# A change to a kernel

A Trainium2 kernel in raw Bass. Each change is traced through the code before it is run; then its result is given, and at the end why.

## The inputs

From the reference program:

~~~python
kernel_name = 'mk_conv_preact_d2_conv_nchw64_704276'
_drawn_inputs = setup_inputs
def setup_inputs(seed: int = 0):
    np.random.seed(seed)
    _w = jnp.asarray
    def _rec_inputs():
        import jax
        import jax.numpy as jnp
        _gk = jax.random.key(seed)
        x = -7.109e-05 + 0.9999 * jax.random.normal(jax.random.fold_in(_gk, 1), (16, 64, 256, 256), jnp.float32)
        return x
    x = _rec_inputs()
    def _L0_conv_setup():
        import jax, jax.numpy as jnp
        import numpy as np
        B, C, H, W, K = (16, 64, 256, 256, 7)
        PAD = K // 2
        HID = C // 4
        key = jax.random.key(seed)
        k_x, k_w1, k_w2 = jax.random.split(key, 3)
        x = jax.random.normal(k_x, (B, C, H, W), dtype=jnp.float32)
        w1 = jax.random.normal(k_w1, (C, HID), dtype=jnp.float32) * (1.0 / np.sqrt(C))
        b1 = jnp.zeros((HID,), dtype=jnp.float32)
        w2 = jax.random.normal(k_w2, (HID, C * K * K), dtype=jnp.float32) * (1.0 / np.sqrt(HID))
        b2 = jnp.zeros((C * K * K,), dtype=jnp.float32)
        return {'x': x, 'w1': w1, 'b1': b1, 'w2': w2, 'b2': b2}
    _L0_conv_all = _L0_conv_setup()
    _L0_conv_in = {k: v for k, v in _L0_conv_all.items() if k in ('w1', 'b1', 'w2', 'b2', )}
    del _L0_conv_all
    def _L1_conv_setup():
        import jax, jax.numpy as jnp
        import numpy as np
        BLOCK = 8
        BIT = 8
        def _dct_mat(n=BLOCK):
            i = np.arange(n)
            k = np.arange(n)[:, None]
            D = np.cos(np.pi * (2 * i + 1) * k / (2 * n))
            s = np.full((n, 1), np.sqrt(2.0 / n))
            s[0, 0] = np.sqrt(1.0 / n)
            return jnp.asarray((D * s).astype(np.float32))
        key = jax.random.key(seed)
        k1, _ = jax.random.split(key)
        N, C, H, W = (16, 64, 256, 256)
        x = jax.random.normal(k1, (N, C, H, W), dtype=jnp.float32)
        q_table = jnp.ones((8, 8), dtype=jnp.float32)
        return {'x': x, 'q_table': q_table, 'is_encoder': 1}
    _L1_conv_all = _L1_conv_setup()
    _L1_conv_in = {k: v for k, v in _L1_conv_all.items() if k in ('q_table', )}
    del _L1_conv_all
    return {
        "x": x,
        "L0_conv_w1": _L0_conv_in["w1"],
        "L0_conv_b1": _L0_conv_in["b1"],
        "L0_conv_w2": _L0_conv_in["w2"],
        "L0_conv_b2": _L0_conv_in["b2"],
        "L1_conv_q_table": _L1_conv_in["q_table"],
    }
def setup_inputs(seed=0):
    import zlib
    import numpy as np
    out = dict(_drawn_inputs(seed))
    spreads = {'L0_conv_b1': (0.0, 0.1), 'L0_conv_b2': (0.0, 0.1), 'L1_conv_q_table': (1.0, 0.2)}
    factors = {'L0_conv_w1': 33.651}
    for name, (base, spread) in spreads.items():
        noise = np.random.default_rng([zlib.crc32(name.encode()), seed]).standard_normal(out[name].shape)
        drawn = base * np.exp(spread * noise) if base else spread * noise
        out[name] = jnp.asarray(drawn.astype(out[name].dtype))
    for name, factor in factors.items():
        out[name] = (out[name] * factor).astype(out[name].dtype)
    return out
~~~

## The kernel

This version passes the check below. Parts that the changes do not touch are left out, as marked.

~~~python
from contextlib import ExitStack
import numpy as np
import concourse.bass as bass
from concourse import mybir
F32 = mybir.dt.float32
I8 = mybir.dt.int8
I32 = mybir.dt.int32
ALU = mybir.AluOpType
ACT = mybir.ActivationFunctionType
B, C, H, W = 16, 64, 256, 256
TAPS, PAD, HID = 7, 3, 16
NQ = TAPS * TAPS
EPS = 1e-5
P = 128
NCH = B * C
PAIRS = NCH // 2
BLK = 32
NBLK = H // BLK
PB = 2 * NBLK
SH = 3
HALO0 = SH * BLK
KP = HALO0 + SH * 2 * PAD
STEPS = -(-TAPS // SH)
WP = W + 2 * PAD
SLOTS = BLK + 2 * PAD
JOBS = C // 2
JS = 4
SLICES = -(-STEPS * SLOTS // JS)
NSLOT = SLICES * JS
HW = H * W
NH = 2
IMG = NH * W
DEEP = 4
GROUPS = PAIRS // DEEP
BG = JOBS // DEEP
MLP_STEPS = 8
LEAD = 2 * JOBS + MLP_STEPS
def constants():
    sel = np.zeros((NSLOT, NQ, KP), np.float32)
    def partition(shift, row):
        if row < 0:
            return HALO0 + 2 * PAD * shift + row + PAD
        if row >= BLK:
            return HALO0 + 2 * PAD * shift + PAD + row - BLK
        return BLK * shift + row
    for t in range(STEPS):
        for slot in range(SLOTS):
            edge = "top" if slot < PAD else "bottom" if slot >= PAD + BLK else ""
            m = slot if edge == "top" else slot - 2 * PAD if edge else slot - PAD
            for dy in range(TAPS):
                row = m + dy - PAD
                if edge == "top" and row < 0:
                    row = -row
                if edge == "bottom" and row >= BLK:
                    row = 2 * (BLK - 1) - row
                for s in range(SH):
                    dx = SH * t + s
                    if dx < TAPS:
                        sel[t * SLOTS + slot, dy * TAPS + dx, partition(s, row)] += 1
    sel = sel.reshape(SLICES, JS, NQ, KP).transpose(0, 2, 1, 3).reshape(SLICES, NQ, JS * KP)
    i, k = np.arange(8), np.arange(8)[:, None]
    d = np.cos(np.pi * (2 * i + 1) * k / 16) * np.where(k == 0, np.sqrt(1 / 8), np.sqrt(2 / 8))
    dct = np.kron(np.eye(P // 8), d.astype(np.float32).T).astype(np.float32)
    cols = np.zeros((P, 4 + HID), np.float32)
    cols[:, 0] = np.where(np.arange(P) % 8 == 0, -8.0, 0.0)
    cols[NQ // 2, 1] = 1.0
    cols[:HID, 4:] = np.eye(HID)
    return {"c_sel": np.ascontiguousarray(sel), "c_dct": dct, "c_cols": cols}
def build(nc, x, w1, b1, w2, b2, q_table, c_sel, c_dct, c_cols, out):
    x_rows = x.rearrange("b c h w -> (b c h) w")
    out_rows = out.rearrange("b c h w -> (b c h) w")
    PR = 2 * H
    with ExitStack() as ctx:
        def sb(name, shape, dt=F32):
            return ctx.enter_context(nc.sbuf_tensor(name, shape, dt))
        def psum(name, shape):
            return ctx.enter_context(nc.psum_tensor(name, shape, F32))
        def sem(name):
            return ctx.enter_context(nc.semaphore(name))
        xb = [sb(f"xb{i}", [P, PB * WP]) for i in range(DEEP)]
        xb3 = [t[:, :].rearrange("p (j w) -> p j w", w=WP) for t in xb]
        bt = sb("bt", [P, 2 * C * NSLOT])
        bands = bt[:, :].rearrange("p (c s) -> p c s", s=NSLOT)
        stage = [sb(f"stage{i}", [P, 2, STEPS, 3, BLK]) for i in range(2)]
        sel = [sb(f"sel{i}", [NQ, JS * KP]) for i in range(2)]
        wjob = [sb(f"wjob{i}", [NQ, C]) for i in range(2)]
        v = [sb(f"v{i}", [P, 2, IMG]) for i in range(DEEP)]
        y = [sb(f"y{i}", [P, 2, IMG]) for i in range(2)]
        xq = [sb(f"xq{i}", [P, 2, IMG], I8) for i in range(2)]
        o = [sb(f"o{i}", [P, 2, IMG]) for i in range(2)]
        invq = sb("invq", [P, IMG])
        q8 = sb("q8", [P, 8])
        dct = sb("dct", [P, P])
        cols = sb("cols", [P, 4 + HID])
        kern = sb("kern", [NQ, 2 * C])
        c0 = sb("c0", [P, 4 * C])
        ones = sb("ones", [P, P])
        avg = sb("avg", [P, P])
        neg1 = sb("neg1", [NQ, P])
        xs = [sb(f"xs{i}", [P, 2 * IMG]) for i in range(DEEP)]
        st = sb("st", [P, C, 6])
# ... lines 102 to 110 left out
        logits, sig, kmean = (sb(n, [NQ, C]) for n in ("logits", "sig", "kmean"))
# ... lines 112 to 125 left out
        ps_band = psum("ps_band", [P, IMG])
        ps_small = psum("ps_small", [P, IMG])
        consts_in = sem("consts_in")
        params_in = sem("params_in")
        consts_set = sem("consts_set")
# ... lines 131 to 133 left out
        w2q_ready = sem("w2q_ready")
# ... lines 135 to 137 left out
        row_means_ready = sem("row_means_ready")
        means_product = sem("means_product")
        dev_chain = sem("dev_chain")
# ... lines 141 to 151 left out
        kernel_chain = sem("kernel_chain")
# ... lines 153 to 156 left out
        kernels_ready = sem("kernels_ready")
        pair_in = [sem(f"pair_in{i}") for i in range(DEEP)]
        sel_in = [sem(f"sel_in{i}") for i in range(2)]
        wjob_ready = sem("wjob_ready")
# ... lines 161 to 179 left out
        gmom_product = sem("gmom_product")
# ... lines 181 to 187 left out
        rstd1_done = sem("rstd1_done")
        def pair_n(i):
            return i + DEEP + 1
        def chan_n(i, ch):
            return 2 * (i + DEEP) + ch + 1
        def job_n(k):
            return k + 3
        block = ctx.enter_context(nc.Block())
        @block.sync
        def _(sp):
            sp.dma_start(dct[:, :], c_dct).then_inc(consts_in, 16)
            sp.dma_start(cols[:, :], c_cols).then_inc(consts_in, 16)
            for g in range(P // 8):
                sp.dma_start(q8[8 * g:8 * g + 8, :], q_table).then_inc(consts_in, 16)
            sp.dma_start(w2s, w2).then_inc(params_in, 16)
            sp.dma_start(w1b[:, :, :], w1.rearrange("(o c) h -> o c h", o=1).broadcast_to([NQ, C, HID]))\
              .then_inc(params_in, 16)
            sp.dma_start(b1b[:, :], b1.rearrange("(o h) -> o h", o=1).broadcast_to([NQ, HID])).then_inc(params_in, 16)
            with nc.allow_non_contiguous_dma(reason="a table of 3136 numbers, once"):
                sp.dma_start(b2s[:, :], b2.rearrange("(c q) -> q c", q=NQ)).then_inc(params_in, 16)
            def load_stat(j, buf):
                sp.wait_ge(stat_read, pair_n(j - DEEP))
                sp.dma_start(xs[buf][:, :].rearrange("p (u w) -> p u w", w=W),
                             x_rows[bass.ds(j * PR, PR), :].rearrange("(u p) w -> p u w", p=P))\
                  .then_inc(stat_in[buf], 16)
            def load_sel(k, par):
                sp.wait_ge(band_product, job_n(k - 2))
                sp.dma_start(sel[par][:, :], c_sel[bass.ds(k % JOBS % SLICES, 1), :, :].rearrange("o q n -> (o q) n"))\
                  .then_inc(sel_in[par], 16)
            def load_pair(i, buf):
                sp.wait_ge(conv_done, chan_n(i - DEEP, 1))
                to = slice(PAD, PAD + W)
                src = x_rows[bass.ds(i * PR, PR), :].rearrange("(j r) w -> r j w", r=BLK)
                sp.dma_start(xb3[buf][0:BLK, :, to], src).then_inc(pair_in[buf], 16)
                src = x_rows[bass.ds(i * PR + BLK - PAD, PR - BLK), :].rearrange("(j r) w -> r j w", r=BLK)
                sp.dma_start(xb3[buf][HALO0:HALO0 + PAD, 1:PB, to], src[0:PAD, :, :]).then_inc(pair_in[buf], 16)
                src = x_rows[bass.ds(i * PR + BLK, PR - BLK), :].rearrange("(j r) w -> r j w", r=BLK)
                sp.dma_start(xb3[buf][HALO0 + PAD:HALO0 + 2 * PAD, 0:PB - 1, to], src[0:PAD, :, :])\
                  .then_inc(pair_in[buf], 16)
            def shift_pair(i, buf):
                sp.wait_ge(padded, i + 1)
                for s in range(1, SH):
                    for rows, first in ((BLK, 0), (2 * PAD, HALO0)):
                        sp.dma_start(xb[buf][first + rows * s:first + rows * (s + 1), 0:PB * WP - s],
                                     xb[buf][first:first + rows, s:PB * WP]).then_inc(shifted[buf], 16)
            def store_pair(i, par):
                sp.wait_ge(o_ready, pair_n(i))
                sp.dma_start(out_rows[bass.ds(i * PR, PR), :].rearrange("(u p) w -> p u w", p=P),
                             o[par][:, :, :].rearrange("p c (u w) -> p (c u) w", w=W)).then_inc(out_sent[par], 16)
            def step(i, buf, stat=True, behind=True, pair=True, slices=True):
                if stat:
                    load_stat(i + LEAD + DEEP - 1, (buf - 1) % DEEP)
                shift_pair(i + 1, (buf + 1) % DEEP)
                if behind:
                    store_pair(i - 2, buf % 2)
                if pair:
                    load_pair(i + DEEP, buf)
                if slices:
                    load_sel(i + 2 + JOBS, buf % 2)
            with sp.Fori(0, LEAD // DEEP) as n:
                for k in range(DEEP):
                    load_stat(DEEP * n + k, k)
            for k in range(DEEP - 1):
                load_stat(LEAD + k, k)
            sp.wait_ge(xb_zeroed, DEEP)
            for k in range(DEEP):
                load_pair(k, k)
            for k in range(2):
                load_sel(JOBS + k, k)
            shift_pair(0, 0)
            stat_end, sel_end = PAIRS - LEAD - DEEP + 1, PAIRS - JOBS - 2
            for k in range(DEEP):
                step(k, k, behind=(k >= 2))
            with sp.Fori(1, stat_end // DEEP) as n:
                for k in range(DEEP):
                    step(DEEP * n + k, k)
# ... lines 264 to 279 left out
            for par in range(2):
                sp.wait_ge(out_sent[par], 16 * (PAIRS // 2 + 1))
        @block.gpsimd
        def _(pool):
            nc.gpsimd.memset(ones[:, :], 1.0).then_inc(consts_set, 1)
            nc.gpsimd.memset(avg[:, :], 1.0 / P).then_inc(consts_set, 1)
            nc.gpsimd.memset(neg1[:, :], -1.0).then_inc(consts_set, 1)
            pool.sem_inc(wjob_ready, 2)
            pool.sem_inc(staged, DEEP)
            pool.sem_inc(out_sent[0], 16)
            pool.sem_inc(out_sent[1], 16)
            for t in xb:
                nc.gpsimd.memset(t[:, :], 0.0).then_inc(xb_zeroed, 1)
            def copy_kernels(k, par):
                pool.wait_ge(kernels_ready, k // JOBS + 1)
                pool.wait_ge(band_product, job_n(k - 2))
                pool.sem_inc(waited_pool, 1)
                nc.gpsimd.tensor_copy(wjob[par][:, :], kern[:, bass.ds(k // JOBS % 2 * C, C)]).then_inc(wjob_ready, 1)
            def stage_bands(i, par):
                pool.wait_ge(conv_done, chan_n(i - 2, 1))
                pool.wait_ge(band_stored, (i // JOBS) * JOBS + (JOBS + 2))
                pool.sem_inc(waited_pool, 1)
                src = bands[0:KP, bass.ds((2 * i) % (2 * C), 2), 0:STEPS * SLOTS]\
                    .rearrange("p c (t s) -> p c t s", s=SLOTS)
                to = stage[par]
                for ch in range(2):
                    nc.gpsimd.tensor_copy(to[0:KP, ch, :, 0, 0:PAD], src[:, ch, :, 0:PAD])
                    nc.gpsimd.tensor_copy(to[0:KP, ch, :, 0, PAD:BLK], src[:, ch, :, 2 * PAD:PAD + BLK])
                    nc.gpsimd.tensor_copy(to[0:KP, ch, :, 1, :], src[:, ch, :, PAD:PAD + BLK])
                    nc.gpsimd.tensor_copy(to[0:KP, ch, :, 2, 0:BLK - PAD], src[:, ch, :, PAD:BLK])
                    last = nc.gpsimd.tensor_copy(to[0:KP, ch, :, 2, BLK - PAD:BLK], src[:, ch, :, PAD + BLK:SLOTS])
                last.then_inc(staged, 1)
            with pool.Fori(0, JOBS // 2) as n:
                for par in range(2):
                    copy_kernels(2 * n + par, par)
            with pool.Fori(0, (PAIRS - JOBS) // 2) as n:
                for par in range(2):
                    copy_kernels(2 * n + (par + JOBS), par)
                    stage_bands(2 * n + par, par)
            with pool.Fori((PAIRS - JOBS) // 2, PAIRS // 2) as n:
                for par in range(2):
                    stage_bands(2 * n + par, par)
        @block.tensor
        def _(pe):
            pe.sem_inc(conv_done, 2 * DEEP)
            pe.sem_inc(a_done, 2 * DEEP)
            pe.sem_inc(b_done, 2 * DEEP)
            pe.sem_inc(band_product, 2)
            pe.sem_inc(gmom_product, DEEP)
            pe.wait_ge(consts_set, 3)
            def mlp(b, part):
                if part == 1:
                    pe.wait_ge(row_means_ready, b + 1)
                    pe.matmul(ps_small[:, C:2 * C], avg[:, :], mp[:, :], start=True, stop=True)\
                      .then_inc(means_product, 1)
                if part == 2:
                    pe.wait_ge(deviations_ready, b + 1)
                    pe.matmul(ps_small[:, 2 * C:3 * C], ones[:, :], m2[:, :], start=True, stop=True)\
                      .then_inc(deviations_product, 1)
                if part == 6:
                    pe.wait_ge(kmean_ready, b + 1)
                    pe.matmul(ps_small[:, 3 * C:4 * C], neg1[:, :], kmean[:, :], start=True, stop=True)\
                      .then_inc(c0_product, 1)
            def band_job(k, par):
                pe.wait_ge(sel_in[par], (k // 2) * 16 + 16)
                pe.wait_ge(wjob_ready, job_n(k))
                pe.wait_ge(band_stored, job_n(k - 1))
                for s in range(JS):
                    last = pe.matmul(ps_band[0:KP, s * C:(s + 1) * C], sel[par][:, s * KP:(s + 1) * KP],
                                     wjob[par][:, :], start=True, stop=True)
                last.then_inc(band_product, 1)
            def conv(i, buf, ch):
                pe.wait_ge(v_ready, chan_n(i - 1, ch))
                order = [(1, (0, 1), 1), (2, (0, 1), 1), (0, (0,), 0), (3, (0,), 1), (0, (1,), 1), (3, (1,), 2)]
                for t in range(STEPS):
                    for c, us, kind in order:
                        j = ch * NBLK + c + 4 * us[0]
                        rhs = xb3[buf][0:KP, j:j + 4 * (len(us) - 1) + 1:4, SH * t:SH * t + W]
                        to = ps_conv[BLK * c:BLK * (c + 1), ch, us[0] * W:(us[-1] + 1) * W]
                        last = pe.matmul(to, stage[buf % 2][0:KP, ch, t, kind, :], rhs,
                                         start=(t == 0 and us[0] == 0), stop=(t == STEPS - 1),
                                         skip_group_check=True)
                last.then_inc(conv_done, 1)
            def dct_a(i, buf, ch):
                pe.wait_ge(v_ready, chan_n(i, ch))
                pe.wait_ge(y_ready, chan_n(i - 1, ch))
                for u in range(NH):
                    for wh in range(2):
                        src = v[buf][:, ch, u * W + wh * P:u * W + (wh + 1) * P]
                        to = ps_a[:, ch, (wh * NH + u) * P:(wh * NH + u + 1) * P]
                        last = pe.matmul(to, src, dct[:, :], start=True, stop=True)
                last.then_inc(a_done, 1)
            def dct_b(i, par, ch):
                pe.wait_ge(y_ready, chan_n(i, ch))
                pe.wait_ge(xq_ready, chan_n(i - 1, ch))
                for u in range(NH):
                    for wh in range(2):
                        src = y[par][:, ch, (wh * NH + u) * P:(wh * NH + u + 1) * P]
                        to = ps_b[:, ch, u * W + wh * P:u * W + (wh + 1) * P]
                        last = pe.matmul(to, src, dct[:, :], start=True, stop=True)
                last.then_inc(b_done, 1)
            def group_moments(i, par, kernels=None):
                pe.wait_ge(mom_ready, i + 1)
                pe.wait_ge(gmom_read, pair_n(i - 1))
                if kernels:
                    mlp(*kernels)
                pe.matmul(ps_small[:, 0:2], avg[:, :], mom[par][:, :], start=True, stop=True)\
                  .then_inc(gmom_product, 1)
            def step(i, buf, behind=True, jobs=True, kernels=None):
                pe.wait_ge(shifted[buf], i // DEEP * (16 * 2 * (SH - 1)) + 16 * 2 * (SH - 1))
                pe.wait_ge(staged, pair_n(i))
                conv(i, buf, 0)
                if behind:
                    group_moments(i - 1, 1 - buf % 2, kernels)
                if jobs:
                    band_job(i + JOBS, buf % 2)
                conv(i, buf, 1)
                if behind:
                    dct_pair(i - 1, (buf - 1) % DEEP)
            def dct_pair(i, buf):
                for ch in range(2):
                    dct_a(i, buf, ch)
                for ch in range(2):
                    dct_b(i, buf % 2, ch)
            pe.wait_ge(consts_in, 16 * (2 + P // 8))
            pe.wait_ge(params_in, 64)
            for c in range(C):
                last = pe.matmul(ps_conv[0:NQ, c // 32, (c % 32) * HID:(c % 32 + 1) * HID],
                                 w2s[:, c * NQ:(c + 1) * NQ], cols[0:HID, 4:4 + HID], start=True, stop=True)
            last.then_inc(w2q_product, 1)
            for part in range(MLP_STEPS):
                mlp(0, part)
            pe.wait_ge(w2q_ready, 1)
            with pe.Fori(0, JOBS // 2) as n:
                for par in range(2):
# ... lines 415 to 417 left out
            def mlp_steps(b):
                for s in range(MLP_STEPS):
                    step(JOBS * b + (JOBS - MLP_STEPS + s), s % DEEP, kernels=(b + 2, s))
# ... lines 421 to 426 left out
            with pe.Fori(1, B - 2) as b:
                with pe.Fori(0, BG - MLP_STEPS // DEEP) as g:
                    for k in range(DEEP):
                        step(JOBS * b + DEEP * g + k, k)
                mlp_steps(b)
            with pe.Fori((B - 2) * BG, (B - 1) * BG) as g:
                for k in range(DEEP):
                    step(DEEP * g + k, k)
            with pe.Fori((B - 1) * BG, GROUPS) as g:
                for k in range(DEEP):
                    step(DEEP * g + k, k, jobs=False)
            group_moments(PAIRS - 1, 1)
            dct_pair(PAIRS - 1, DEEP - 1)
        @block.scalar
        def _(act):
            act.sem_inc(v_ready, 2 * DEEP)
            act.sem_inc(y_ready, 2 * DEEP)
            act.sem_inc(band_stored, 2)
            def mlp(b, part):
                if part == 2:
                    act.wait_ge(gvar_ready, b + 1)
                    nc.scalar.activation(gstd[:, :], gvar[:, :], ACT.Sqrt).then_inc(gstd_ready, 1)
                if part == 3:
                    act.wait_ge(pre_ready, b + 1)
                    nc.scalar.activation(hidden[:, :], pre[:, :], ACT.Gelu).then_inc(hidden_ready, 1)
                if part == 4:
                    act.wait_ge(logits_ready, b + 1)
                    nc.scalar.activation(sig[:, :], logits[:, :], ACT.Sigmoid).then_inc(sig_ready, 1)
            def load_sel(k, par):
                act.wait_ge(band_product, job_n(k - 2))
                act.dma_start(sel[par][:, :], c_sel[bass.ds(k % JOBS % SLICES, 1), :, :].rearrange("o q n -> (o q) n"))\
                   .then_inc(sel_in[par], 16)
            def store_bands(k, guard):
                act.wait_ge(band_product, job_n(k))
                if guard is not None:
                    act.wait_ge(staged, pair_n(guard))
                to = bands[0:KP, bass.ds(((k // JOBS) % 2) * C, C), bass.ds(k % JOBS % SLICES * JS, JS)]
                nc.scalar.activation(to, ps_band[0:KP, 0:JS * C].rearrange("p (s c) -> p c s", c=C), ACT.Identity)\
                  .then_inc(band_stored, 1)
            def read_conv(i, buf, ch):
                act.wait_ge(conv_done, chan_n(i, ch))
                if ch == 0:
                    act.wait_ge(c0_ready, i // JOBS + 1)
                act.wait_ge(o_ready, pair_n(i - DEEP))
                nc.scalar.activation(v[buf][:, ch, :], ps_conv[:, ch, :], ACT.Identity,
                                     bias=c0[:, bass.ds((2 * i + ch) % (4 * C), 1)]).then_inc(v_ready, 1)
            def read_a(i, par, ch):
                act.wait_ge(a_done, chan_n(i, ch))
                act.wait_ge(b_done, chan_n(i - 2, ch))
                nc.scalar.activation(y[par][:, ch, :], ps_a[:, ch, :], ACT.Identity).then_inc(y_ready, 1)
            def sqrt(i, par):
                act.wait_ge(var1_ready, i + 1)
                nc.scalar.activation(std1[par][:, :], var1[par][:, :], ACT.Sqrt).then_inc(std1_ready, 1)
            def step(i, buf, behind=True, jobs=True, kernels=None):
                read_conv(i, buf, 0)
                if jobs:
                    store_bands(i + JOBS, i)
                read_conv(i, buf, 1)
                if behind:
                    sqrt(i - 1, 1 - buf % 2)
                    for ch in range(2):
                        read_a(i - 1, 1 - buf % 2, ch)
                if kernels:
                    mlp(*kernels)
            for k in range(2):
                load_sel(k, k)
            act.wait_ge(w2q_product, 1)
            nc.scalar.activation(w2q[:, :, :].rearrange("q c h -> q (c h)"),
                                 ps_conv[0:NQ, :, :].rearrange("q k n -> q (k n)"), ACT.Identity)\
              .then_inc(w2q_ready, 1)
            for part in range(MLP_STEPS):
                mlp(0, part)
# ... lines 499 to 506 left out
            def mlp_steps(b):
                for s in range(MLP_STEPS):
                    step(JOBS * b + (JOBS - MLP_STEPS + s), s % DEEP, kernels=(b + 2, s))
# ... lines 510 to 530 left out
        def _(dve):
# ... lines 532 to 536 left out
            pairs = lambda t: t[:, :].rearrange("p (g k) -> p g k", k=2)
            def chain(done, b, steps):
                def link(ins):
                    made.append(ins)
                    assert len(made) <= steps
                    ins.then_inc(done, 1)
                    dve.wait_ge(done, steps * b + len(made))
                made = []
                return link
            def stats(j, buf):
                dve.wait_ge(stat_in[buf], j // DEEP * 16 + 16)
                for ch in range(2):
                    last = v_.bn_stats(st[:, bass.ds(j % JOBS * 2 + ch, 1), :].rearrange("p o s -> p (o s)"),
                                       xs[buf][:, ch * IMG:(ch + 1) * IMG])
                last.then_inc(stat_read, 1)
            def mlp(b, part):
                if part == 0:
                    dve.wait_ge(stat_read, b * JOBS + (JOBS + DEEP))
                    mean_e, m2_e, mean_o, m2_o = (st[:, :, k] for k in (1, 2, 4, 5))
                    link = chain(mean_chain, b, 5)
# ... lines 557 to 560 left out
                    link(v_.tensor_tensor(mp[:, :], mean_e, mean_o, ALU.add))
                    v_.tensor_scalar(mp[:, :], mp[:, :], 0.5, None, ALU.mult).then_inc(row_means_ready, 1)
                if part == 1:
                    dve.wait_ge(means_product, b + 1)
# ... lines 565 to 582 left out
                if part == 3:
# ... lines 584 to 598 left out
                    link(v_.tensor_reduce(pre[:, :], by_unit, mybir.AxisListType.X, ALU.add))
                    v_.tensor_tensor(pre[:, :], pre[:, :], b1b[:, :], ALU.add).then_inc(pre_ready, 1)
                if part == 4:
                    dve.wait_ge(hidden_ready, b + 1)
                    link = chain(logit_chain, b, 2)
                    by_channel = prod[:, :].rearrange("q (c h) -> q c h", h=HID)
                    link(v_.tensor_tensor(by_channel, w2q[:, :, :],
                                          hidden[:, :].unsqueeze(1).broadcast_to([NQ, C, HID]), ALU.mult))
                    link(v_.tensor_reduce(logits[:, :], by_channel, mybir.AxisListType.X, ALU.add))
                    v_.tensor_tensor(logits[:, :], logits[:, :], b2s[:, :], ALU.add).then_inc(logits_ready, 1)
                if part == 5:
                    dve.wait_ge(sig_ready, b + 1)
                    link = chain(kernel_chain, b, 1)
                    link(v_.tensor_tensor(sig[:, :], sig[:, :], rstd[0:NQ, :], ALU.mult))
                    v_.tensor_tensor(kmean[:, :], sig[:, :], gmean[0:NQ, :], ALU.mult).then_inc(kmean_ready, 1)
                    v_.tensor_scalar(kern[:, bass.ds(b % 2 * C, C)], sig[:, :], cols[0:NQ, 1:2], None, ALU.add)\
                      .then_inc(kernels_ready, 1)
                if part == 6:
                    dve.wait_ge(c0_product, b + 1)
                    v_.tensor_copy(c0[:, bass.ds(b % 4 * C, C)], ps_small[:, 3 * C:4 * C]).then_inc(c0_ready, 1)
            def pad(i, buf):
                dve.wait_ge(pair_in[buf], i // DEEP * (16 * 3) + 16 * 3)
                for first, rows in ((0, BLK), (HALO0, 2 * PAD)):
                    t = xb3[buf][first:first + rows, :, :]
                    v_.tensor_copy(t[:, :, 0:PAD], t[:, :, 2 * PAD:PAD:-1])
                    last = v_.tensor_copy(t[:, :, PAD + W:WP], t[:, :, PAD + W - 2:W - 2:-1])
                last.then_inc(padded, 1)
            def moments(i, buf):
                par = buf % 2
                for ch in range(2):
                    dve.wait_ge(v_ready, chan_n(i, ch))
                    last = v_.bn_stats(bst[par][:, ch, :], v[buf][:, ch, :])
                last.then_inc(bst_done, 1)
                dve.wait_ge(bst_done, i + 1)
                dve.sem_inc(waited_dve, 1)
                v_.bn_aggr(mom[par][:, :], bst[par][:, :, :].rearrange("p c s -> p (c s)")).then_inc(aggr_done, 1)
                dve.wait_ge(aggr_done, i + 1)
                v_.scalar_tensor_tensor(mom[par][:, 1:2], mom[par][:, 0:1], mom[par][:, 0:1], mom[par][:, 1:2],
                                        ALU.mult, ALU.add).then_inc(mom_ready, 1)
            def variance(i, par):
                dve.wait_ge(gmom_product, pair_n(i))
                v_.tensor_copy(gmom[par][:, :], ps_small[:, 0:2]).then_inc(gmom_read, 1)
                dve.wait_ge(gmom_read, pair_n(i))
                v_.tensor_scalar(dcb[par][:, :], cols[:, 0:1], gmom[par][:, 0:1], None, ALU.mult)
                v_.scalar_tensor_tensor(nvar[par][:, :], gmom[par][:, 0:1], gmom[par][:, 0:1], gmom[par][:, 1:2],
                                        ALU.mult, ALU.subtract).then_inc(nvar_done, 1)
                dve.wait_ge(nvar_done, i + 1)
                v_.tensor_scalar(var1[par][:, :], nvar[par][:, :], -1.0, EPS, ALU.mult, ALU.add).then_inc(var1_ready, 1)
            def inverse_deviation(i, par):
                dve.wait_ge(std1_ready, i + 1)
                v_.reciprocal(r0[par][:, :], std1[par][:, :]).then_inc(r0_done, 1)
                dve.wait_ge(r0_done, i + 1)
                v_.scalar_tensor_tensor(nt[par][:, :], r0[par][:, :], r0[par][:, 0:1], var1[par][:, :],
                                        ALU.mult, ALU.mult).then_inc(nt1_done, 1)
                dve.wait_ge(nt1_done, i + 1)
                v_.tensor_scalar(nt[par][:, :], nt[par][:, :], -0.5, 1.5, ALU.mult, ALU.add).then_inc(nt2_done, 1)
                dve.wait_ge(nt2_done, i + 1)
                v_.tensor_tensor(rstd1[par][:, :], r0[par][:, :], nt[par][:, :], ALU.mult).then_inc(rstd1_done, 1)
            def quantize(i, par):
                for ch in range(2):
                    dve.wait_ge(b_done, chan_n(i, ch))
                    dc = ps_b[:, ch, 0:IMG:8]
                    v_.tensor_scalar(dc, dc, dcb[par][:, 0:1], None, ALU.add).then_inc(dc_done, 1)
                    dve.wait_ge(dc_done, 2 * i + (ch + 1))
                    if ch == 0:
                        dve.wait_ge(rstd1_done, i + 1)
                    v_.scalar_tensor_tensor(xq[par][:, ch, :], ps_b[:, ch, :], rstd1[par][:, 0:1], invq[:, :],
                                            ALU.mult, ALU.mult).then_inc(xq_ready, 1)
            def add(i, buf):
                par = buf % 2
                dve.wait_ge(xq_ready, chan_n(i, 1))
                dve.wait_ge(out_sent[par], (i // 2) * 16 + 16)
                v_.tensor_tensor(o[par][:, :, :], xq[par][:, :, :], v[buf][:, :, :], ALU.add).then_inc(o_ready, 1)
            def finish(i, buf):
                inverse_deviation(i, buf % 2)
                quantize(i, buf % 2)
                add(i, buf)
            def step(i, buf, behind=2, stat=True, ahead=True, kernels=None):
                if behind > 1:
                    finish(i - 2, (buf - 2) % DEEP)
                if behind > 0:
                    variance(i - 1, 1 - buf % 2)
                if kernels:
                    mlp(*kernels)
                if stat:
                    stats(i + LEAD, buf)
                if ahead:
                    pad(i + 2, (buf + 2) % DEEP)
                moments(i, buf)
            def mlp_steps(b, stat=True):
                for s in range(MLP_STEPS):
                    step(JOBS * b + (JOBS - MLP_STEPS + s), s % DEEP, stat=stat, kernels=(b + 2, s))
            dve.wait_ge(params_in, 64)
            dve.wait_ge(consts_in, 16 * (2 + P // 8))
            link = chain(invq_chain, 0, 1)
            link(v_.reciprocal(q8[:, :], q8[:, :]))
            for n in range(IMG // 8):
                last = v_.tensor_copy(invq[:, 8 * n:8 * n + 8], q8[:, :])
            last.then_inc(invq_ready, 1)
            for b in range(2):
                with dve.Fori(b * BG, (b + 1) * BG) as g:
                    for k in range(DEEP):
                        stats(DEEP * g + k, k)
                if b == 0:
                    dve.wait_ge(w2q_ready, 1)
                for part in range(MLP_STEPS):
                    mlp(b, part)
            with dve.Fori(2 * BG, LEAD // DEEP) as g:
                for k in range(DEEP):
                    stats(DEEP * g + k, k)
            dve.wait_ge(invq_ready, 1)
            pad(0, 0)
            pad(1, 1)
            for i in range(DEEP):
                step(i, i, i)
            with dve.Fori(1, BG - MLP_STEPS // DEEP) as g:
                for k in range(DEEP):
                    step(DEEP * g + k, k)
# ... lines 717 to 734 left out
_INS = ["x", "L0_conv_w1", "L0_conv_b1", "L0_conv_w2", "L0_conv_b2", "L1_conv_q_table"]
def kernel(**inputs):
# ... lines 737 to 740 left out
    for name, a in [(n, inputs[n]) for n in _INS] + list(constants().items()):
        a = np.ascontiguousarray(a)
        arrays[f"in_{name}"] = a
        args.append(nc.dram_tensor(f"in_{name}", a.shape, mybir.dt.from_np(a.dtype), kind="ExternalInput").ap())
    args.append(nc.dram_tensor("out_0", (B, C, H, W), F32, kind="ExternalOutput").ap())
# ... lines 746 to 749 left out
~~~

## The check

Each version is built for the chip and then run in the instruction-level simulator with its race detector on. The run must end, and the outputs must be finite and agree with the reference within bounds. A version can fail by a data race, a semaphore race, a deadlock, NaN or inf, wrong values, a read of memory that it has not written, or a refusal by the build. The simulator fills memory that was never written with NaN and refuses most reads of bytes that still belong to an earlier tile.

## Change 1, to the kernel above

~~~diff
--- before.py
+++ after.py
@@ -3,6 +3,7 @@
 import concourse.bass as bass
 from concourse import mybir
 F32 = mybir.dt.float32
+BF16 = mybir.dt.bfloat16
 I8 = mybir.dt.int8
 I32 = mybir.dt.int32
 ALU = mybir.AluOpType
@@ -27,6 +28,8 @@
 JS = 4
 SLICES = -(-STEPS * SLOTS // JS)
 NSLOT = SLICES * JS
+PART2 = 64
+KQ = PART2 + NQ
 HW = H * W
 NH = 2
 IMG = NH * W
@@ -58,6 +61,9 @@
                     if dx < TAPS:
                         sel[t * SLOTS + slot, dy * TAPS + dx, partition(s, row)] += 1
     sel = sel.reshape(SLICES, JS, NQ, KP).transpose(0, 2, 1, 3).reshape(SLICES, NQ, JS * KP)
+    bits = np.zeros((SLICES, KQ, JS * KP), np.uint16)
+    for first in (0, PART2):
+        bits[:, first:first + NQ] = sel * 0x3F80
     i, k = np.arange(8), np.arange(8)[:, None]
     d = np.cos(np.pi * (2 * i + 1) * k / 16) * np.where(k == 0, np.sqrt(1 / 8), np.sqrt(2 / 8))
     dct = np.kron(np.eye(P // 8), d.astype(np.float32).T).astype(np.float32)
@@ -65,7 +71,7 @@
     cols[:, 0] = np.where(np.arange(P) % 8 == 0, -8.0, 0.0)
     cols[NQ // 2, 1] = 1.0
     cols[:HID, 4:] = np.eye(HID)
-    return {"c_sel": np.ascontiguousarray(sel), "c_dct": dct, "c_cols": cols}
+    return {"c_sel": bits.view(np.int32), "c_dct": dct, "c_cols": cols}
 def build(nc, x, w1, b1, w2, b2, q_table, c_sel, c_dct, c_cols, out):
     x_rows = x.rearrange("b c h w -> (b c h) w")
     out_rows = out.rearrange("b c h w -> (b c h) w")
@@ -82,8 +88,8 @@
         bt = sb("bt", [P, 2 * C * NSLOT])
         bands = bt[:, :].rearrange("p (c s) -> p c s", s=NSLOT)
         stage = [sb(f"stage{i}", [P, 2, STEPS, 3, BLK]) for i in range(2)]
-        sel = [sb(f"sel{i}", [NQ, JS * KP]) for i in range(2)]
-        wjob = [sb(f"wjob{i}", [NQ, C]) for i in range(2)]
+        sel = [sb(f"sel{i}", [KQ, JS * KP], BF16) for i in range(2)]
+        wjob = [sb(f"wjob{i}", [KQ, 2 * C], BF16) for i in range(2)]
         v = [sb(f"v{i}", [P, 2, IMG]) for i in range(DEEP)]
         y = [sb(f"y{i}", [P, 2, IMG]) for i in range(2)]
         xq = [sb(f"xq{i}", [P, 2, IMG], I8) for i in range(2)]
@@ -92,7 +98,8 @@
         q8 = sb("q8", [P, 8])
         dct = sb("dct", [P, P])
         cols = sb("cols", [P, 4 + HID])
-        kern = sb("kern", [NQ, 2 * C])
+        kern = sb("kern", [KQ, 2 * 2 * C], BF16)
+        krest = [sb(f"krest{i}", [NQ, C]) for i in range(2)]
         c0 = sb("c0", [P, 4 * C])
         ones = sb("ones", [P, P])
         avg = sb("avg", [P, P])
@@ -212,7 +219,7 @@
                   .then_inc(stat_in[buf], 16)
             def load_sel(k, par):
                 sp.wait_ge(band_product, job_n(k - 2))
-                sp.dma_start(sel[par][:, :], c_sel[bass.ds(k % JOBS % SLICES, 1), :, :].rearrange("o q n -> (o q) n"))\
+                sp.dma_start(sel[par][:, :].bitcast(I32), c_sel[bass.ds(k % JOBS % SLICES, 1), :, :].rearrange("o q n -> (o q) n"))\
                   .then_inc(sel_in[par], 16)
             def load_pair(i, buf):
                 sp.wait_ge(conv_done, chan_n(i - DEEP, 1))
@@ -244,13 +251,15 @@
                     load_pair(i + DEEP, buf)
                 if slices:
                     load_sel(i + 2 + JOBS, buf % 2)
-            with sp.Fori(0, LEAD // DEEP) as n:
+            with sp.Fori(0, 2 * JOBS // DEEP) as n:
                 for k in range(DEEP):
                     load_stat(DEEP * n + k, k)
-            for k in range(DEEP - 1):
-                load_stat(LEAD + k, k)
             sp.wait_ge(xb_zeroed, DEEP)
-            for k in range(DEEP):
+            for k in range(2):
+                load_pair(k, k)
+            for j in range(2 * JOBS, LEAD + DEEP - 1):
+                load_stat(j, j % DEEP)
+            for k in range(2, DEEP):
                 load_pair(k, k)
             for k in range(2):
                 load_sel(JOBS + k, k)
@@ -284,6 +293,7 @@
             nc.gpsimd.memset(ones[:, :], 1.0).then_inc(consts_set, 1)
             nc.gpsimd.memset(avg[:, :], 1.0 / P).then_inc(consts_set, 1)
             nc.gpsimd.memset(neg1[:, :], -1.0).then_inc(consts_set, 1)
+            nc.gpsimd.memset(kern[:, :], 0.0).then_inc(consts_set, 1)
             pool.sem_inc(wjob_ready, 2)
             pool.sem_inc(staged, DEEP)
             pool.sem_inc(out_sent[0], 16)
@@ -294,7 +304,7 @@
                 pool.wait_ge(kernels_ready, k // JOBS + 1)
                 pool.wait_ge(band_product, job_n(k - 2))
                 pool.sem_inc(waited_pool, 1)
-                nc.gpsimd.tensor_copy(wjob[par][:, :], kern[:, bass.ds(k // JOBS % 2 * C, C)]).then_inc(wjob_ready, 1)
+                nc.gpsimd.tensor_copy(wjob[par][:, :], kern[:, bass.ds(k // JOBS % 2 * (2 * C), 2 * C)]).then_inc(wjob_ready, 1)
             def stage_bands(i, par):
                 pool.wait_ge(conv_done, chan_n(i - 2, 1))
                 pool.wait_ge(band_stored, (i // JOBS) * JOBS + (JOBS + 2))
@@ -326,7 +336,7 @@
             pe.sem_inc(b_done, 2 * DEEP)
             pe.sem_inc(band_product, 2)
             pe.sem_inc(gmom_product, DEEP)
-            pe.wait_ge(consts_set, 3)
+            pe.wait_ge(consts_set, 4)
             def mlp(b, part):
                 if part == 1:
                     pe.wait_ge(row_means_ready, b + 1)
@@ -345,8 +355,10 @@
                 pe.wait_ge(wjob_ready, job_n(k))
                 pe.wait_ge(band_stored, job_n(k - 1))
                 for s in range(JS):
-                    last = pe.matmul(ps_band[0:KP, s * C:(s + 1) * C], sel[par][:, s * KP:(s + 1) * KP],
-                                     wjob[par][:, :], start=True, stop=True)
+                    to = ps_band[0:KP, s * C:(s + 1) * C]
+                    pe.matmul(to, sel[par][:, s * KP:(s + 1) * KP], wjob[par][:, 0:C], start=True, stop=False)
+                    last = pe.matmul(to, sel[par][0:NQ, s * KP:(s + 1) * KP], wjob[par][0:NQ, C:2 * C],
+                                     start=False, stop=True)
                 last.then_inc(band_product, 1)
             def conv(i, buf, ch):
                 pe.wait_ge(v_ready, chan_n(i - 1, ch))
@@ -389,18 +401,16 @@
                 pe.wait_ge(shifted[buf], i // DEEP * (16 * 2 * (SH - 1)) + 16 * 2 * (SH - 1))
                 pe.wait_ge(staged, pair_n(i))
                 conv(i, buf, 0)
+                conv(i, buf, 1)
                 if behind:
+                    dct_a(i - 1, (buf - 1) % DEEP, 0)
                     group_moments(i - 1, 1 - buf % 2, kernels)
+                    dct_a(i - 1, (buf - 1) % DEEP, 1)
                 if jobs:
                     band_job(i + JOBS, buf % 2)
-                conv(i, buf, 1)
                 if behind:
-                    dct_pair(i - 1, (buf - 1) % DEEP)
-            def dct_pair(i, buf):
-                for ch in range(2):
-                    dct_a(i, buf, ch)
-                for ch in range(2):
-                    dct_b(i, buf % 2, ch)
+                    for ch in range(2):
+                        dct_b(i - 1, 1 - buf % 2, ch)
             pe.wait_ge(consts_in, 16 * (2 + P // 8))
             pe.wait_ge(params_in, 64)
             for c in range(C):
@@ -436,7 +446,10 @@
                 for k in range(DEEP):
                     step(DEEP * g + k, k, jobs=False)
             group_moments(PAIRS - 1, 1)
-            dct_pair(PAIRS - 1, DEEP - 1)
+            for ch in range(2):
+                dct_a(PAIRS - 1, DEEP - 1, ch)
+            for ch in range(2):
+                dct_b(PAIRS - 1, 1, ch)
         @block.scalar
         def _(act):
             act.sem_inc(v_ready, 2 * DEEP)
@@ -454,7 +467,7 @@
                     nc.scalar.activation(sig[:, :], logits[:, :], ACT.Sigmoid).then_inc(sig_ready, 1)
             def load_sel(k, par):
                 act.wait_ge(band_product, job_n(k - 2))
-                act.dma_start(sel[par][:, :], c_sel[bass.ds(k % JOBS % SLICES, 1), :, :].rearrange("o q n -> (o q) n"))\
+                act.dma_start(sel[par][:, :].bitcast(I32), c_sel[bass.ds(k % JOBS % SLICES, 1), :, :].rearrange("o q n -> (o q) n"))\
                    .then_inc(sel_in[par], 16)
             def store_bands(k, guard):
                 act.wait_ge(band_product, job_n(k))
@@ -478,14 +491,15 @@
                 act.wait_ge(var1_ready, i + 1)
                 nc.scalar.activation(std1[par][:, :], var1[par][:, :], ACT.Sqrt).then_inc(std1_ready, 1)
             def step(i, buf, behind=True, jobs=True, kernels=None):
-                read_conv(i, buf, 0)
+                for ch in range(2):
+                    read_conv(i, buf, ch)
+                if behind:
+                    for ch in range(2):
+                        read_a(i - 1, 1 - buf % 2, ch)
                 if jobs:
                     store_bands(i + JOBS, i)
-                read_conv(i, buf, 1)
                 if behind:
                     sqrt(i - 1, 1 - buf % 2)
-                    for ch in range(2):
-                        read_a(i - 1, 1 - buf % 2, ch)
                 if kernels:
                     mlp(*kernels)
             for k in range(2):
@@ -608,11 +622,17 @@
                     v_.tensor_tensor(logits[:, :], logits[:, :], b2s[:, :], ALU.add).then_inc(logits_ready, 1)
                 if part == 5:
                     dve.wait_ge(sig_ready, b + 1)
-                    link = chain(kernel_chain, b, 1)
+                    link = chain(kernel_chain, b, 6)
                     link(v_.tensor_tensor(sig[:, :], sig[:, :], rstd[0:NQ, :], ALU.mult))
                     v_.tensor_tensor(kmean[:, :], sig[:, :], gmean[0:NQ, :], ALU.mult).then_inc(kmean_ready, 1)
-                    v_.tensor_scalar(kern[:, bass.ds(b % 2 * C, C)], sig[:, :], cols[0:NQ, 1:2], None, ALU.add)\
-                      .then_inc(kernels_ready, 1)
+                    at = b % 2 * (2 * C)
+                    link(v_.tensor_scalar(sig[:, :], sig[:, :], cols[0:NQ, 1:2], None, ALU.add))
+                    link(v_.tensor_copy(kern[0:NQ, bass.ds(at, C)], sig[:, :]))
+                    link(v_.tensor_tensor(krest[0][:, :], sig[:, :], kern[0:NQ, bass.ds(at, C)], ALU.subtract))
+                    link(v_.tensor_copy(kern[PART2:KQ, bass.ds(at, C)], krest[0][:, :]))
+                    link(v_.tensor_tensor(krest[1][:, :], krest[0][:, :], kern[PART2:KQ, bass.ds(at, C)],
+                                          ALU.subtract))
+                    v_.tensor_copy(kern[0:NQ, bass.ds(at + C, C)], krest[1][:, :]).then_inc(kernels_ready, 1)
                 if part == 6:
                     dve.wait_ge(c0_product, b + 1)
                     v_.tensor_copy(c0[:, bass.ds(b % 4 * C, C)], ps_small[:, 3 * C:4 * C]).then_inc(c0_ready, 1)
@@ -676,36 +696,43 @@
             def step(i, buf, behind=2, stat=True, ahead=True, kernels=None):
                 if behind > 1:
                     finish(i - 2, (buf - 2) % DEEP)
-                if behind > 0:
-                    variance(i - 1, 1 - buf % 2)
-                if kernels:
-                    mlp(*kernels)
-                if stat:
+                late = kernels and kernels[1] == 0
+                if stat and not late:
                     stats(i + LEAD, buf)
                 if ahead:
                     pad(i + 2, (buf + 2) % DEEP)
                 moments(i, buf)
+                reads_bank = kernels and kernels[1] in (1, 2, 6)
+                if reads_bank:
+                    mlp(*kernels)
+                if behind > 0:
+                    variance(i - 1, 1 - buf % 2)
+                if kernels and not reads_bank:
+                    mlp(*kernels)
+                if stat and late:
+                    stats(i + LEAD, buf)
             def mlp_steps(b, stat=True):
                 for s in range(MLP_STEPS):
                     step(JOBS * b + (JOBS - MLP_STEPS + s), s % DEEP, stat=stat, kernels=(b + 2, s))
             dve.wait_ge(params_in, 64)
             dve.wait_ge(consts_in, 16 * (2 + P // 8))
+            dve.wait_ge(consts_set, 4)
             link = chain(invq_chain, 0, 1)
             link(v_.reciprocal(q8[:, :], q8[:, :]))
             for n in range(IMG // 8):
                 last = v_.tensor_copy(invq[:, 8 * n:8 * n + 8], q8[:, :])
             last.then_inc(invq_ready, 1)
-            for b in range(2):
-                with dve.Fori(b * BG, (b + 1) * BG) as g:
-                    for k in range(DEEP):
-                        stats(DEEP * g + k, k)
-                if b == 0:
-                    dve.wait_ge(w2q_ready, 1)
-                for part in range(MLP_STEPS):
-                    mlp(b, part)
-            with dve.Fori(2 * BG, LEAD // DEEP) as g:
+            with dve.Fori(0, BG) as g:
                 for k in range(DEEP):
                     stats(DEEP * g + k, k)
+            dve.wait_ge(w2q_ready, 1)
+            for part in range(MLP_STEPS):
+                mlp(0, part)
+                for k in range(DEEP):
+                    stats(JOBS + DEEP * part + k, k)
+            for part in range(MLP_STEPS):
+                mlp(1, part)
+                stats(2 * JOBS + part, part % DEEP)
             dve.wait_ge(invq_ready, 1)
             pad(0, 0)
             pad(1, 1)
~~~

### Trace

1. The diff, hunk by hunk.
 - Constants: `BF16`, `PART2 = 64`, `KQ = 64 + 49 = 113`. `c_sel` becomes bf16 bit patterns viewed as int32.
 - SBUF: `sel` is `[113, 456]` bf16, `wjob` `[113, 128]` bf16, `kern` `[113, 256]` bf16; `krest` is two new `[49, 64]` fp32 tensors.
 - SP: `load_sel` loads through `bitcast(I32)`; the opening order of `load_stat` and `load_pair` changes.
 - Pool: a fourth `consts_set` increment from the `kern` memset; the `copy_kernels` width is 128.
 - PE: waits for `consts_set` 4; `band_job` runs two matmuls per slice into `ps_band`; `step` is reordered and `dct_pair` removed.
 - ACT: the `load_sel` load goes through `bitcast(I32)`; `step` is reordered.
 - DVE: `mlp` part 5 has a chain of 6; `step` is reordered around `variance` and `mlp`; the prologue interleaves `stats` with `mlp`.

2. Constants. Is the table the right shape? KP = 96 + 18 = 114 and JS*KP = 456, so uint16 `[SLICES, 113, 456]` viewed as int32 is `[SLICES, 113, 228]`. `sel[par].bitcast(I32)` is also `[113, 228]`. Each (slot, dy, dx) names one partition once, so entries are 0 or 1, and 0x3F80 is bf16 1.0. This closes.

3. Unwritten rows 49..63 of the matmul operands? `bits = np.zeros(...)` covers them in `sel`. `memset(kern[:, :], 0.0)` covers them in `kern`, and `copy_kernels` copies all 113 rows into `wjob`. DVE waits for `consts_set` 4 before it writes `kern`, and Pool reads `kern` after `kernels_ready`. This closes on the new `dve.wait_ge(consts_set, 4)`.

4. `band_job` accumulation. For s = 0 the first matmul starts columns 0..63 and the second, with `start=False`, adds to them. For s = 1 the start clears the bits of the whole bank, but the data of columns 0..63 stays and no later matmul adds there. The Trainium skill's PSUM page says a start clears bits and not data. Each group finishes before the next opens, so the sums are right. Rows 0..48 carry the high part, 64..112 the middle and the second matmul the low part.

5. `mlp` part 5, operand by operand. The chain of 6 has six `link` calls: multiply by `rstd`, add the centre, copy high, subtract, copy middle, subtract. The count agrees.
 - `krest[0] = sig - kern[0:NQ, ...]`: both SBUF inputs start at partition 0. Legal.
 - `v_.tensor_copy(kern[PART2:KQ, bass.ds(at, C)], krest[0][:, :])`: one input at 0, output at 64, 49 partitions. Nothing stated refuses this.
 - `v_.tensor_tensor(krest[1][:, :], krest[0][:, :], kern[PART2:KQ, bass.ds(at, C)], ALU.subtract)`: the first SBUF input starts at partition 0, the second at partition 64.
 Is that pair allowed? The Trainium skill's VectorE page states that the compiler back end compares the start partitions of the SBUF inputs of `tensor_tensor` and refuses the instruction with NCC_IBIR297 when they differ. Here 0 differs from 64. Neither input is in PSUM, so no exemption applies. The line is traced for `mlp(0, 5)` in the prologue, so it is in every build. On the chip this would also be a two-quadrant instruction of the kind that can hang with a later one. The suspicion follows through to a refusal at build.

6. SP opening order. `load_stat` at j = 74 needs `stat_read` 75, which is reached after `stats(70)` if that semaphore is seeded with DEEP (the line is left out). DVE performs all 72 prologue `stats` without needing a pair. `load_pair(0..3)` waits for `conv_done` 2, 4, 6, 8, and PE seeds 8. `xb_zeroed` comes from Pool memsets that wait for nothing. No cycle here.

7. `st` overwritten early? `stats(JOBS + 4*part)` follows `mlp(0, part)`, so slots of batch 0 are overwritten after part 0. Printed `mlp` part 0 takes `mean_e` and the rest from `st`; most of the remaining lines of parts 0 and 1 are left out. In steady state `late` keeps `stats` for 32(b+3) after part 0 of batch b+2. It agrees with the former order, in which `mlp(*kernels)` part 0 also preceded that `stats`, and later parts ran after further `stats`.

8. PE and ACT step order. PE at step i runs conv 0 and 1, `dct_a(i-1, 0)`, the moments, `dct_a(i-1, 1)`, the band job, then `dct_b`. ACT reads conv 0 and 1, then `read_a`, then stores the band. `dct_a(i-1, 0)` needs `y_ready` of i-2, which ACT gave at step i-1. `dct_b(i-1)` needs `y_ready` of i-1 from `read_a`, which precedes `store_bands`. `sqrt(i-1)` waits for `var1_ready`, given by DVE after `moments(i)`, which needs only both `read_conv`. No cycle.

9. The `ps_small` bank. PE `group_moments` issues the `mlp` matmul and then `pe.matmul(ps_small[:, 0:2], ...)` with no wait between them. Formerly DVE ran `variance(i - 1)` first, and its `gmom_product` wait covered both matmuls. Now, for parts 1, 2 and 6, DVE runs `mlp` before `variance`. Part 6 waits for `c0_product` only and then copies `ps_small[:, 3 * C:4 * C]`. Does anything keep PE's `[:, 0:2]` write off that bank during the copy? `gmom_read` was awaited before the `mlp` matmul, and `mom_ready` i was already satisfied. No semaphore orders the two. The same 2 KiB bank and quadrants are touched by a TensorE write and a VectorE read, which the PSUM page calls a collision. This is a second fault, of kind B, met only if the program is built and run.

10. Weighing. Step 5's subtract with SBUF inputs at partitions 0 and 64 is certain on any schedule and is met while building. Step 9's bank conflict would be met during the run. The forecast is a refusal by the build, with the unordered access to `ps_small` as the next candidate should the build accept the instruction.

Verdict before the run: the build refuses it (chance of passing: 8 in 100).

### Result

The version failed with a data race.

~~~text
PsumBankConflict: PSUM bank conflict (core 0): DVE READ(ps_small) and the earlier PE WRITE(ps_small) both use PSUM bank 7, partitions 0-31, and nothing orders them: the earlier instruction is PE instruction #1876 and engine DVE is only synchronized with PE instructions through #1875.
Prior Instruction I-2416 :  PE Matmult out=[dt.float32@ps_small_set:[[512, 128], [1, 2]]] in=[dt.float32@mom0_set:[[2, 128], [1, 2]], dt.float32@avg_set:[[128, 128], [1, 128]]] start_tensor_calc=True stop_tensor_calc=True tile_size=(128, 128) tile_position=(0, 0)  update:S[gmom_product]++1
Current Instruction I-7901 : DVE TensorCopy wait:S[row_means_ready]>=3 out=[dt.float32@mch_set:[[64, 128], [1, 64]]] in=[dt.float32@ps_small_set+64:[[512, 128], [1, 64]]]  update:S[dev_chain]++1
~~~

## Trying a fix

Step 9 found this fault. PE #1876 is the `ps_small[:, 0:2]` matmul from `mom0`; #1875 is the `mlp` matmul that `means_product` covers. DVE's copy from `ps_small_set+64` belongs to part 1, b = 2. Parts 1, 2 and 6 need `gmom_product` before reading.

~~~diff
--- before.py
+++ after.py
@@ -705,4 +705,5 @@
                 reads_bank = kernels and kernels[1] in (1, 2, 6)
                 if reads_bank:
+                    dve.wait_ge(gmom_product, pair_n(i - 1))
                     mlp(*kernels)
                 if behind > 0:
~~~

The new wait orders both PE writes before the DVE read. The next PE write to `ps_small` waits for `gmom_read`, given by `variance(i - 1)` after that read. The count i + 4 is the one `variance` already awaits, and PE needs only earlier DVE steps to reach it. A deadlock would follow if part 2, whose lines are left out, waited for `gstd_ready`; that wait likely sits in part 3. A later hidden fault remains possible. Chance of passing: 79 in 100.

The patched version passed the check.

The check now passes, so the added wait orders the read after both PE writes, and part 2 holds no `gstd_ready` wait that blocks the run; the patched version was not run on a chip. It is a cure that keeps the reordering and gives up only the overlap of DVE's `mlp` parts 1, 2 and 6 with the moments matmul. That #1875 is the `mlp` matmul is inferred from PE's order; the message does not name it. That part 2 reads `ps_small` rests on left-out lines and is taken from the tuple `(1, 2, 6)` of `reads_bank`.

## Why change 1 failed

The rule comes from the message: two engines that use one PSUM bank on the same 32-partition quadrant must be ordered, whatever the columns. In the passing kernel `variance(i - 1, ...)` came first, and its `gmom_product` wait put DVE past the moments matmul, the later of the two.

A run on a chip could go wrong: the Trainium skill's PSUM page says a TensorE write and a VectorE read on one bank and quadrant at once raise `PSUM_COLLISION`, disjoint columns included, and readers mostly get wrong data.

The trace in hindsight. Step 9 found the fault. It worked through part 6, where the message reports part 1, the first of the parts it listed. The mistakes were step 5's certainty and the ranking in step 10 that rested on it.

Step 5 took `v_.tensor_tensor(krest[1][:, :], krest[0][:, :], kern[PART2:KQ, bass.ds(at, C)], ALU.subtract)` as a certain refusal. The VectorE page does say that the compiler back end compares start partitions and gives NCC_IBIR297. The build here went through with inputs starting at 0 and 64, and the patched version keeps the line and passes. So this check's build did not refuse the line by that rule; the printed code could not show that. The page's hang condition needs a later Vector instruction with no wait on this one. `link` gives the subtract an increment of `kernel_chain` and awaits it at once, so the condition is not met here, and step 5's remark about a hang does not apply.

Step 9's point that no wait separates the two matmuls holds for the order in `group_moments`: `mom_ready` and `gmom_read` are both awaited before `mlp(*kernels)`.

To carry over. When a reorder moves a PSUM access ahead of a wait on another engine, list that engine's accesses to the same bank and quadrant, other columns included, and check that each is still ordered before or after the moved one.
